# A change to a kernel

A Trainium2 kernel in raw Bass. Each change is traced through the code before it is run; then its result is given, and at the end why.

## The inputs

From the reference program:

~~~python
kernel_name = 'mk_conv_attn_hybrid_d4_conv_nhwc768_r4_3de461'
~~~

The reference program's inputs, by name, type and shape:

~~~text
x: float32 [4, 48, 48, 192]
L0_conv_rope_cos: float32 [2304, 12]
L0_conv_rope_sin: float32 [2304, 12]
L0_conv_Wq: float32 [96, 192]
L0_conv_Wk: float32 [96, 192]
L0_conv_Wv: float32 [96, 192]
L0_conv_q_bias: float32 [96]
L0_conv_v_bias: float32 [96]
L0_conv_Wp: float32 [192, 96]
L0_conv_bp: float32 [192]
L1_conv_w1: complex64 [4, 48, 48]
L1_conv_b1: complex64 [4, 48]
L1_conv_w2: complex64 [4, 48, 48]
L1_conv_b2: complex64 [4, 48]
L1_conv_Wb: float32 [192, 192]
L1_conv_bb: float32 [192]
L2_attn_Wq: float32 [192, 192]
L2_attn_bq: float32 [192]
L2_attn_Wk: float32 [192, 192]
L2_attn_bk: float32 [192]
L2_attn_Wv: float32 [192, 192]
L2_attn_bv: float32 [192]
L2_attn_Wc: float32 [192, 192]
L2_attn_bc: float32 [192]
L2_ffn_switch_w: float32 [192, 8]
L2_ffn_switch_b: float32 [8]
L2_ffn_w1: float32 [8, 192, 768]
L2_ffn_b1: float32 [8, 768]
L2_ffn_w2: float32 [8, 768, 192]
L2_ffn_b2: float32 [8, 192]
L3_attn_Wq: float32 [192, 192]
L3_attn_bq: float32 [192]
L3_attn_Wk: float32 [192, 192]
L3_attn_bk: float32 [192]
L3_attn_Wv: float32 [192, 192]
L3_attn_bv: float32 [192]
L3_ffn_weight: float32 [192, 192]
~~~

## The kernel

This version passes the check below. Parts that the changes do not touch are left out, as marked.

~~~python
import concourse.bass as bass
from concourse import mybir
from contextlib import ExitStack
F32, BF16, I32 = mybir.dt.float32, mybir.dt.bfloat16, mybir.dt.int32
ALU = mybir.AluOpType
ACT = mybir.ActivationFunctionType
X = mybir.AxisListType.X
P = 128
def allocators(nc, ctx, stage):
    ctx.enter_context(nc.cleanup_on_exit())
    def sb(name, shape, dtype):
        return ctx.enter_context(nc.sbuf_tensor(f"{stage}_{name}", shape, dtype))
    def ps(name, shape, dtype):
        return ctx.enter_context(nc.psum_tensor(f"{stage}_{name}", shape, dtype))
# ... lines 15 to 22 stand in the diff
        self.TILES = N // P
        self.CHUNKS = 6
        self.W = N // self.CHUNKS
        self.TPC = self.TILES // self.CHUNKS
        self.TURNS = 2 * self.CHUNKS
        HC = self.HC
        self.group_mean, self.identity = group_mean, identity
# ... lines 30 to 48 left out
    def each_image(self, eng, body):
        with eng.Fori(0, self.images // 2 - 1) as pair:
            for i in range(2):
                for c in range(self.CHUNKS):
                    body(pair * 2 + i, i, c, 2)
# ... lines 54 to 56 left out
    def load(self, sp, b, i, image, first=False):
# ... lines 58 to 60 left out
    def transposes(self, pe, b, i, c, first=False):
# ... lines 62 to 64 left out
        for half in range(2):
# ... lines 66 to 68 left out
            for k in range(self.TPC):
                last = nc.tensor.transpose(self.turned[half][0:HC, k * P:(k + 1) * P],
                                           self.x_in[i][:, c * self.TPC + k, half * HC:(half + 1) * HC],
                                           self.identity[:, :])
            last.then_inc(self.tr_full, 1)
    def copies(self, act, b, i, c, read=None, read_count=0):
        if read is not None and c == 0:
            act.wait_ge(read, read_count)
        for half in range(2):
            act.wait_ge(self.tr_full, b * self.TURNS + 2 * c + half + 1)
            self.nc.scalar.copy(self.xn[i][0:self.HC, half, c * self.W:(c + 1) * self.W],
# ... lines 80 to 125 left out
def rope_projections(nc, x, w_qkv, rotation, cos, sin, group_mean, ident, q_parts, k_parts, v_rows, heads, eps):
    images, N, C = x.shape
    HC = C // 2
    D = cos.shape[0]
    d = D // heads
    with ExitStack() as ctx:
        sb, ps, sem = allocators(nc, ctx, "rope")
        identity = sb("identity", [P, P], F32)
# ... lines 134 to 137 left out
        gn = GroupNorm(nc, sb, ps, sem, images, N, C, mean_matrix, identity)
        CH, W, TPC = gn.CHUNKS, gn.W, gn.TPC
# ... lines 140 to 155 left out
        def _(sp):
# ... lines 157 to 161 left out
            def body(b, i, c, following):
# ... lines 163 to 167 left out
                done = parts_out[c % 2]
                sp.dma_start(q_parts[b, 0:3, :, chunk].rearrange("s p n -> p s n"), parts[c % 2][:, 0, :, :]).then_inc(done, 16)
                sp.dma_start(q_parts[b, 3:5, :, chunk].rearrange("s p n -> p s n"), parts[c % 2][:, 0, 0:2, :]).then_inc(done, 16)
                sp.dma_start(k_parts[b, :, :, chunk].rearrange("s p n -> p s n"), parts[c % 2][:, 1, :, :]).then_inc(done, 16)
# ... lines 172 to 189 left out
        def _(pe):
            def body(b, i, c, following):
# ... lines 192 to 203 left out
                for t in range(TPC):
                    at = c * W + t * P
                    nc.tensor.matmul(v_bank[:, t, :], xn[:, 0, at:at + P], w[:, 0, 2, :], start=True, stop=False)
                    done = nc.tensor.matmul(v_bank[:, t, :], xn[0:HC, 1, at:at + P], w[0:HC, 1, 2, :],
                                            start=False, stop=True)
                done.then_inc(v_full, 1)
# ... lines 210 to 216 left out
                for r in range(2):
                    done = nc.tensor.matmul(rot_bank[0:D, r, 0:W], swap[:, :], linear[c % 2][:, r, :], start=True, stop=True)
                done.then_inc(rot_full, 1)
# ... lines 220 to 230 left out
        def _(act):
            def body(b, i, c, following):
                k = b * CH + c
                act.wait_ge(split_done, b * CH + max(c - 1, 0))
                for r in range(2):
                    act.wait_ge(qk_full, k * 2 + r + 1)
                    nc.scalar.copy(linear[c % 2][:, r, :], qk_bank[r][0:D, 0:W]).then_inc(qk_copied, 1)
# ... lines 238 to 254 left out
        def _(dve):
            def body(b, i, c, following):
# ... lines 257 to 265 left out
                nc.vector.tensor_tensor(turned_part[:, :, :], rot_bank[0:D, :, 0:W],
                                        sin_sb[:, chunk].unsqueeze(1).to_broadcast(both), ALU.mult).then_inc(rot_used, 1)
                nc.vector.tensor_tensor(value, value, cos_sb[:, chunk].unsqueeze(1).to_broadcast(both), ALU.mult)
# ... lines 269 to 291 left out
def split_terms(nc, dve, parts, value, rest):
    nc.vector.tensor_copy(parts[0], value)
    dve.drain()
    nc.vector.tensor_tensor(rest, value, parts[0], ALU.subtract)
    dve.drain()
    nc.vector.tensor_copy(parts[1], rest)
    dve.drain()
    return nc.vector.tensor_tensor(parts[2], rest, parts[1], ALU.subtract)
def softmax_heads(nc, q_parts, k_parts, q_runs, k_runs, v_rows, ident, m_rows, out_rows, N, d, scale):
    n_heads = v_rows.shape[0]
    heads = q_parts.shape[2] // d
    K = sum(n for _, n in q_runs) * d
    RUNS = len(q_runs)
    TILES = N // P
    THIRD = N // 3
    QC = THIRD // 2
    VC = THIRD // 4
    STEPS = 3 * TILES
    GROUP = 4
    PIECES = 3
    PT = TILES // PIECES
# ... lines 313 to 321 stand in the diff
        k_piece = [sb(f"k_piece{i}", [K + 3, PT * P], BF16) for i in range(PIECES)]
        v_piece = [sb(f"v_piece{i}", [P, PT, 32], F32) for i in range(PIECES)]
        q_next = [sb(f"q_next{i}", [K, N], BF16) for i in range(2)]
        k_next = [sb(f"k_next{i}", [K, N], BF16) for i in range(2)]
        probs = [sb(f"probs{i}", [P, THIRD], F32) for i in range(4)]
# ... lines 327 to 346 stand in the diff
        block = ctx.enter_context(nc.Block())
        def load_terms(eng, to, parts, runs, h, at, n, loaded):
            row = 0
            for slot, count in runs:
                eng.dma_start(to[row:row + count * d, 0:n],
                              parts[h // heads, slot:slot + count, bass.ds(h % heads * d, d), at:at + n])\
# ... lines 353 to 355 left out
        def _(sp):
            sp.dma_start(identity[:, :], ident).then_inc(ident_in, 16)
            def load_q(h, i):
                load_terms(sp, q_third[i], q_parts, q_runs, h, i * THIRD, THIRD, q_in[i])
            def load_kv(h, i):
                load_terms(sp, k_piece[i], k_parts, k_runs, h, i * PT * P, PT * P, kv_in[i])
                sp.dma_start(v_piece[i][:, :, :], v_rows[h, :, i * PT:(i + 1) * PT, :]).then_inc(kv_in[i], 16)
            def maxes_to_rows(h):
                sp.wait_ge(terms_ready, h + 1)
                sp.dma_start(m_rows[h, :, :].rearrange("t (j c) -> j t c", c=P), max_terms[:, :, :]).then_inc(maxes_out, 16)
            def load_maxes(h, i):
                sp.wait_ge(maxes_out, (h + 1) * 16)
                sp.dma_start(q_third[i][K:K + 3, :], m_rows[h, :, i * THIRD:(i + 1) * THIRD]).then_inc(maxes_in[i], 16)
# ... lines 369 to 374 left out
            with sp.Fori(0, n_heads - 1) as h:
                for i in range(2):
                    sp.wait_ge(scored, h * STEPS + (i + 1) * TILES)
                    load_q(h + 1, i)
                for i in range(PIECES - 1):
                    sp.wait_ge(valued, h * STEPS + 2 * TILES + (i + 1) * PT)
                    load_kv(h + 1, i)
                    if i == 0:
                        maxes_to_rows(h + 1)
                        for third in range(2):
                            load_maxes(h + 1, third)
                sp.wait_ge(scored, (h + 1) * STEPS)
                load_q(h + 1, 2)
                load_maxes(h + 1, 2)
                sp.wait_ge(valued, (h + 1) * STEPS)
                load_kv(h + 1, PIECES - 1)
        @block.gpsimd
        def _(pool):
            def load_next(h, i):
# ... lines 394 to 400 stand in the diff
                    if g == 0:
# ... lines 402 to 416 stand in the diff
                for i in range(2):
                    head(pair * 2 + i, i, 3)
            for following in range(3, -1, -1):
                head(n_heads - 1 - following, 1 - following % 2, following)
# ... lines 421 to 442 stand in the diff
                    pe.wait_ge(maxes_in[third], (h + 1) * 16)
                if third == 0 and t % PT == 0:
# ... lines 445 to 450 stand in the diff
                        last = nc.tensor.matmul(scores[n % 2][32 * g:32 * g + 32, c, 0:QC], k_piece[t // PT][:, at:at + 32],
                                                q_third[third][:, c * QC:(c + 1) * QC], start=True, stop=True)
                last.then_inc(scored, 1)
            def value(h, n):
# ... lines 455 to 463 stand in the diff
            def exponentials(h, i, following):
                done = 0
                def maxima(n):
                    nonlocal done
# ... lines 468 to 486 stand in the diff
                    maxima(2 * n + 1)
                if following:
                    score(h + 1, 0)
                value(h, STEPS - 2)
                value(h, STEPS - 1)
# ... lines 492 to 505 stand in the diff
        def _(dve):
# ... lines 507 to 530 stand in the diff
        def _(act):
# ... lines 532 to 539 stand in the diff
                    if n >= 4:
# ... lines 541 to 557 stand in the diff
    CH = 6
    W = N // CH
    TPC = W // P
    S = expand.shape[1]
    SW = N // S
    SPC = S // CH
    with ExitStack() as ctx:
        sb, ps, sem = allocators(nc, ctx, "attn_out")
        w = sb("w_out", [D + 1, C], F32)
        copy_rows = sb("copy_rows", [heads * S, S, D], F32)
        rows = [sb(f"rows{i}", [D + 1, N], F32) for i in range(2)]
        totals, inverse = ([sb(f"{n}{i}", [heads * S, SW], F32) for i in range(2)] for n in ("totals", "inverse"))
        residual = [sb(f"residual{i}", [P, TPC, C], F32) for i in range(2)]
        result = [sb(f"result{i}", [P, TPC, C], F32) for i in range(2)]
# ... lines 572 to 581 left out
        def each_image(eng, body):
            with eng.Fori(0, images // 2 - 1) as pair:
                for i in range(2):
                    body(pair * 2 + i, i, True)
# ... lines 586 to 597 left out
        def _(pool):
            for i in range(2):
                nc.gpsimd.memset(rows[i][D:D + 1, :], 1.0).then_inc(ones_row, 1)
                pool.wait_ge(ones_row, i + 1)
            def load_rows(b, i):
                pool.dma_start(totals[i][:, :], head_rows[bass.ds(b * heads, heads), d, :].rearrange("h (s c) -> h s c", s=S)).then_inc(rows_in[i], 16)
                for h in range(heads):
                    pool.dma_start(rows[i][h * d:(h + 1) * d, :], head_rows[b * heads + h, 0:d, :]).then_inc(rows_in[i], 16)
            def image(b, i, following):
                if following:
                    pool.wait_ge(projected, b * CH)
                    pool.nop()
# ... lines 610 to 636 left out
        def _(dve):
# ... lines 638 to 646 left out
            def image(b, i, following):
                for c in range(CH):
                    dve.wait_ge(spread, b * CH + c + 1)
                    part = rows[i][0:D, c * W:(c + 1) * W]
                    nc.vector.tensor_tensor(part, part, spread_bank[c % 2][0:D, 0:W], ALU.mult).then_inc(scaled, 1)
# ... lines 652 to 659 left out
        def _(act):
            with act.Fori(0, images) as b:
                for c in range(CH):
                    act.wait_ge(added, b * CH + c + 1)
                    act.dma_start(tokens(y, b, c), result[c % 2][:, :, :]).then_inc(stored[c % 2], 16)
            for i in range(2):
                act.wait_ge(stored[i], images * (CH // 2) * 16)
def fourier_front(nc, x, w_bias, group_mean, ident, row_dft, y, spectrum, eps):
    images, N, C = x.shape
    HC = C // 2
    TWO, OUT = row_dft.shape
    with ExitStack() as ctx:
        sb, ps, sem = allocators(nc, ctx, "fft_front")
        identity = sb("identity", [P, P], F32)
# ... lines 674 to 676 left out
        gn = GroupNorm(nc, sb, ps, sem, images, N, C, mean_matrix, identity)
        CH, W, TPC = gn.CHUNKS, gn.W, gn.TPC
# ... lines 679 to 682 left out
        result = [sb(f"result{i}", [P, TPC, C], F32) for i in range(2)]
# ... lines 684 to 716 left out
        def _(pe):
            def body(b, i, c, following):
# ... lines 719 to 722 left out
                for n in range(PAIRS):
                    for half in range(2):
                        at = c * W + n * TWO
                        done = nc.tensor.transpose(back_bank[0:TWO, n // 2, (n % 2 * 2 + half) * HC:(n % 2 * 2 + half + 1) * HC],
                                                   xn[0:HC, half, at:at + TWO], identity[0:HC, 0:HC])
                done.then_inc(back_full, 1)
# ... lines 729 to 731 left out
                for t in range(TPC):
                    at = c * W + t * P
                    nc.tensor.matmul(wide_bank[:, t, 0:C], xn[:, 0, at:at + P], w[:, 0, :], start=True, stop=False)
                    done = nc.tensor.matmul(wide_bank[:, t, 0:C], xn[0:HC, 1, at:at + P], w[0:HC, 1, :],
                                            start=False, stop=True)
                done.then_inc(biased, 1)
# ... lines 738 to 803 left out
def fourier_mix(nc, spectrum, column_dft, mix, mix_bias, column_inverse, ident, mixed):
# ... lines 805 to 810 left out
    with ExitStack() as ctx:
        sb, ps, sem = allocators(nc, ctx, "fft_mix")
        identity = sb("identity", [P, P], F32)
# ... lines 814 to 820 left out
        bank = [ps(f"bank{i}", [P, 512], F32) for i in range(4)]
# ... lines 822 to 840 left out
        def _(pe):
            pe.wait_ge(consts_in, 80)
            pe.wait_ge(negated, 1)
            with pe.Fori(0, images) as b:
# ... lines 845 to 881 left out
                for at, width in BACKS:
                    to = take()
                    pe.wait_ge(free, b * USES + 3 * GROUPS + min((at + width - 1) // (2 * C), len(TURNS) - 1) + 1)
# ... lines 885 to 888 left out
        def _(dve):
            dve.wait_ge(consts_in, 80)
            nc.vector.tensor_scalar(weights[:, :, 2, :, :], weights[:, :, 1, :, :], -1.0, None, ALU.mult).then_inc(negated, 1)
# ... lines 892 to 926 left out
def fourier_back(nc, mixed, row_inverse, x, y):
    images, N, C = x.shape
    OUT, TWO = row_inverse.shape
    TILES = N // TWO
    PAIRS = TILES // 2
    PER = 4
    DEEP = 3
    with ExitStack() as ctx:
        sb, ps, sem = allocators(nc, ctx, "fft_back")
        w = sb("row_inverse", [OUT, TWO], F32)
        rows = [sb(f"rows{i}", [OUT, PER, C], F32) for i in range(DEEP)]
        residual = [sb(f"residual{i}", [TWO, PER, C], F32) for i in range(DEEP)]
        result = [sb(f"result{i}", [TWO, PER, C], F32) for i in range(DEEP)]
        bank = [ps(f"bank{i}", [P, 2, 512], F32) for i in range(2)]
# ... lines 941 to 988 left out
    def __init__(self, nc, sb, ps, sem, N, C, identity, turned=None):
        self.nc, self.N, self.C, self.HC = nc, N, C, C // 2
        self.TILES = N // P
        self.CHUNKS = 6
        self.W = N // self.CHUNKS
        self.TPC = self.TILES // self.CHUNKS
        self.identity = identity
# ... lines 996 to 1007 left out
    def load(self, sp, b, image, first=False):
# ... lines 1009 to 1048 left out
def wide_attention(nc, x, w_qk, w_v, w_out, out_bias, ident, y, eps, scale):
    images, N, C = x.shape
    HC = C // 2
    TILES = N // P
    ROWS = N // C
    CHUNKS = [(c, min(512, N - c)) for c in range(0, N, 512)]
    TGROUPS = [(t, min(4, TILES - t)) for t in range(0, TILES, 4)]
    with ExitStack() as ctx:
        sb, ps, sem = allocators(nc, ctx, "wide")
        identity = sb("identity", [P, P], F32)
        wqk, wv = sb("wqk", [HC + 1, 2, 2, 2, P], F32), sb("wv", [HC + 1, 2, C], F32)
        wo, bo = sb("wo", [P, 4, C], F32), sb("bo", [HC, C], F32)
        ring = [ps(f"ring{i}", [P, 512], F32) for i in range(2)]
# ... lines 1062 to 1069 left out
        scores = ps("scores", [P, 5 * 512], F32)
# ... lines 1071 to 1084 left out
        OVER = C - P
# ... lines 1086 to 1119 left out
        def _(pe):
            def projections(b):
                for n in range(USES):
                    pe.wait_ge(proj_free, b * USES + max(n - 3, 0))
                    if n < QK_USES:
                        i, rest = divmod(n, 2 * ln.CHUNKS)
# ... lines 1126 to 1137 left out
            def long_part(i, c):
                at, width = CHUNKS[c]
                nc.tensor.matmul(scores[:, at:at + width], qk_t[:, 0, 0, i * P:(i + 1) * P], qk_t[:, 1, 0, at:at + width],
                                 start=True, stop=False)
            def short_parts(i):
                for c, (at, width) in enumerate(CHUNKS):
                    rows = slice(c % 2 * OVER, c % 2 * OVER + OVER)
# ... lines 1145 to 1147 left out
            def turn(b, i, g):
# ... lines 1149 to 1199 left out
        def _(act):
            with act.Fori(0, images) as b:
                ln.root(act, b)
                ln.copies(act, b, proj_full, b * USES)
                for n in range(USES):
# ... lines 1205 to 1207 left out
                    if n < QK_USES:
                        i, rest = divmod(n, 2 * ln.CHUNKS)
# ... lines 1210 to 1214 left out
                def exponentials(i):
                    act.wait_ge(shifted, b * TILES + i + 1)
                    act.wait_ge(pt_full, (b * TILES + max(i - 1, 0)) * NG)
                    act.wait_ge(scaled, b * TILES + max(i - 1, 0))
                    nc.scalar.activation(probs[i % 2][:, :], scores[:, 0:N], ACT.Exp, bias=shift[:, i % 2:i % 2 + 1],
                                         scale=scale, accum_out=total[:, i % 2:i % 2 + 1]).then_inc(exped, 1)
# ... lines 1221 to 1232 left out
        def _(dve):
# ... lines 1234 to 1251 left out
            def image(b, with_next):
# ... lines 1253 to 1264 left out
                for m in range(TILES // 3):
                    for f in range(2):
                        n = 2 * m + f
                        dve.wait_ge(out_full, b * OUTS + n + 1)
                        rows = residual[:, f, 2 * m:2 * m + 2, :].rearrange("p j c -> p (j c)")
# ... lines 1270 to 1278 left out
        self.nc, self.R, self.T, self.HC, self.identity = nc, rows, tiles, C // 2, identity
# ... lines 1280 to 1304 left out
    def normalise(self, dve, k, i, x, first=False):
# ... lines 1306 to 1315 left out
    def transposes(self, pe, k, i, first=False):
# ... lines 1317 to 1331 left out
def retention_projections(nc, x, rows, slots, top_probs, y, w_qk, w_v, ident, q_parts, k_parts, k_rows, v_rows, heads, eps):
# ... lines 1333 to 1336 left out
    TPC = N // P // CH
    W = TPC * P
    CHUNKS = images * CH
    VH = CH // 2
    with ExitStack() as ctx:
        sb, ps, sem = allocators(nc, ctx, "ret_proj")
        identity = sb("identity", [P, P], F32)
# ... lines 1344 to 1349 left out
        rest = sb("rest", [HC, 2, 2, W], F32)
# ... lines 1351 to 1511 left out
def route_tokens(nc, x, w_route, expert_code, token_row, earlier, ident, rows, slots, top_probs, capacity, eps):
    images, N, C = x.shape
    HC = C // 2
    E = w_route.shape[2]
    T = images * N // P
    CH = 6
    TPC = N // P // CH
    W = TPC * P
    CHUNKS = images * CH
    with ExitStack() as ctx:
        sb, ps, sem = allocators(nc, ctx, "route")
        identity = sb("identity", [P, P], F32)
# ... lines 1524 to 1526 left out
        before_f32, before, ones = sb("before_f32", [P, P], F32), sb("before", [P, P], BF16), sb("ones", [P, P], BF16)
        norm = TokenNorm(nc, sb, ps, sem, P, TPC, C, identity)
# ... lines 1529 to 1533 left out
        top, peak, total, prob, first = (sb(n, [P, T], F32) for n in ("top", "peak", "total", "prob", "first"))
        hot, value, mark = (sb(n, [P, E, T], F32) for n in ("hot", "value", "mark"))
        mark_bf = sb("mark_bf", [P, E, T], BF16)
        sums = [sb(f"sums{i}", [P, E, T], F32) for i in range(2)]
# ... lines 1538 to 1550 left out
        counted, count_summed, ones_set = sem("counted"), sem("count_summed"), sem("ones_set")
# ... lines 1552 to 1567 left out
        def _(sp):
# ... lines 1569 to 1581 left out
            def store(k, i):
                sp.dma_start(chunk_of(rows, k * W + E * capacity), norm.normal[i][:, :, :]).then_inc(own_rows[i], 16)
# ... lines 1584 to 1597 left out
        def _(pool):
            nc.gpsimd.memset(zeros[:, :], 0.0).then_inc(zeros_set, 1)
            pool.wait_ge(zeros_set, 1)
            nc.gpsimd.memset(ones[:, :], 1.0).then_inc(ones_set, 1)
            pool.wait_ge(ones_set, 1)
            norm.set_ones(pool)
            def keep(k, i):
                pool.wait_ge(norm.normed, k + 1)
                pool.nop()
                nc.gpsimd.tensor_copy(tokens[:, bass.ds(k * TPC, TPC), :], norm.normal[i][:, :, :]).then_inc(kept_copy, 1)
# ... lines 1608 to 1618 left out
        def _(pe):
# ... lines 1620 to 1629 left out
            pe.wait_ge(ones_set, 1)
# ... lines 1631 to 1664 left out
        def _(dve):
            def counts(compare, bits):
# ... lines 1667 to 1669 left out
                with nc.allow_low_precision("counts"):
                    nc.vector.reduce_sum(count_bf[:, :], mark[:, :, :], axis=X).then_inc(counted, 1)
            def places(n, marks):
# ... lines 1673 to 1677 left out
                now, width = 0, 1
                while width < T:
# ... lines 1680 to 1682 left out
                    now, width = 1 - now, 2 * width
# ... lines 1684 to 1759 left out
            nc.vector.tensor_tensor(rank[:, :, :], rank[:, :, :], mark[:, :, :], ALU.mult)
# ... lines 1761 to 1764 left out
            nc.vector.tensor_scalar(room[:, :], code[:, :], float(E), float(capacity), ALU.add, ALU.mult)
# ... lines 1766 to 1768 left out
            nc.vector.tensor_tensor(place[:, :, :], place[:, :, :], kept[:, :, :], ALU.mult)
            nc.vector.tensor_reduce(placed[:, :], kept[:, :, :].rearrange("p e t -> p t e"), axis=X, op=ALU.add)
            dve.drain()
            nc.vector.tensor_reduce(slot_f[:, :], place[:, :, :].rearrange("p e t -> p t e"), axis=X, op=ALU.add)
            nc.vector.tensor_scalar(placed[:, :], placed[:, :], -1.0, 1.0, ALU.mult, ALU.add)
            dve.drain()
            nc.vector.tensor_tensor(placed[:, :], placed[:, :], own_row[:, :], ALU.mult)
# ... lines 1776 to 1779 left out
def run_experts(nc, rows, w_in, b_in, w_out, b_out, ident, capacity):
    E, HC, _, F = w_in.shape
    C = 2 * HC
    OVER = C - P
    FT = F // P
    TP = 120
    TILES = capacity // TP
    CHUNKS = 3
    TPC = TILES // CHUNKS
    W = TPC * TP
    with ExitStack() as ctx:
        sb, ps, sem = allocators(nc, ctx, "experts")
        identity = sb("identity", [P, P], F32)
# ... lines 1793 to 1804 left out
        ident_in = sem("ident_in")
        tokens_in, weights_in, stored = ([sem(f"{n}{i}") for i in range(2)] for n in ("tokens_in", "weights_in", "stored"))
        tr_full, tr_copied, hid_full, hid_done, out_full, out_done = (
            sem(n) for n in ("tr_full", "tr_copied", "hid_full", "hid_done", "out_full", "out_done"))
        block = ctx.enter_context(nc.Block())
        NT, NH, NO = 2 * CHUNKS, FT * CHUNKS, 2 * CHUNKS
        WEIGHT_DMAS = 9
# ... lines 1812 to 1818 stand in the diff
                body(E - 2 + i, i, i == 0)
        def chunk_after(e, i, c):
            return (e, i, c + 1) if c + 1 < CHUNKS else (e + 1, 1 - i, 0)
        def bank_of(i, c, f):
            return hid_bank[((i * CHUNKS + c) * FT + f) % 4]
        @block.sync
        def _(sp):
# ... lines 1826 to 1829 left out
                for to, of in [(w1[i][0:HC, :, 0, :], low[:, :, 0, :]), (w1[i][HC:P, :, 0, :], high[0:P - HC, :, 0, :]),
                               (w1[i][0:P - HC, :, 1, :], low[OVER:HC, :, 1, :]), (w1[i][P - HC:P, :, 1, :], high[:, :, 1, :]),
                               (w1_over[i][OVER:P, :, :], high[HC - OVER:HC, :, 0, :]), (w1_over[i][0:OVER, :, :], low[0:OVER, :, 1, :]),
                               (b1[i][:, :], b_in[e, :, :]), (w2[i][:, :, :], w_out[e, :, :, :]),
                               (b2[i][:, :], b_out[e, :].partition_broadcast(TP))]:
                    sp.dma_start(to, of).then_inc(weights_in[i], 16)
            sp.dma_start(identity[:, :], ident).then_inc(ident_in, 16)
# ... lines 1837 to 1843 stand in the diff
                    load_tokens(e + 2, i)
                    sp.wait_ge(out_done, (e + 1) * NO)
# ... lines 1846 to 1852 stand in the diff
                    pool.dma_start(expert_rows(pair * 2 + i), results[i][:, :, :]).then_inc(stored[i], 16)
            for i in range(2):
                pool.wait_ge(stored[i], E // 2 * 16)
        @block.tensor
        def _(pe):
            def turn(e, i, g, first=False):
# ... lines 1859 to 1863 left out
                for t in range(TPC):
                    last = nc.tensor.transpose(tr_bank[part][:, t * TP:(t + 1) * TP],
                                               tokens[i][:, c * TPC + t, part * OVER:part * OVER + P], identity[0:TP, 0:TP])
# ... lines 1867 to 1893 left out
            def body(e, i, following):
                for c in range(CHUNKS):
# ... lines 1896 to 1899 left out
                    if following:
                        turn(e + 1, 1 - i, 2 * c)
# ... lines 1902 to 1904 left out
                    if following:
                        turn(e + 1, 1 - i, 2 * c + 1)
# ... lines 1907 to 1953 left out
def retention_heads(nc, q_parts, k_parts, q_runs, k_runs, v_rows, decay, out_rows, N, d):
    n_heads = v_rows.shape[0]
    heads = q_parts.shape[2] // d
    K = sum(n for _, n in q_runs) * d
    RUNS = len(q_runs)
    TILES = N // P
    HALF = N // 2
    QC = HALF // 3
    VC = HALF // 4
    STEPS = 2 * TILES
    PIECES = 3
    PT = TILES // PIECES
    with ExitStack() as ctx:
        sb, ps, sem = allocators(nc, ctx, "retention")
        table = sb("decay_table", [P, 2 * N - P], F32)
        q_half = [sb(f"q_half{i}", [K, HALF], BF16) for i in range(2)]
        k_piece = [sb(f"k_piece{i}", [K, PT * P], BF16) for i in range(PIECES)]
        v_piece = [sb(f"v_piece{i}", [P, PT, 32], F32) for i in range(PIECES)]
        weights = [sb(f"decayed{i}", [P, HALF], F32) for i in range(4)]
        third = [sb(f"third{i}", [P, QC], F32) for i in range(3)]
        scores = [ps(f"scores{i}", [P, 3, 512], F32) for i in range(2)]
        sums = [ps(f"sums{i}", [P, 512], F32) for i in range(2)]
        result = [sb(f"result{i}", [P, VC], F32) for i in range(2)]
        table_in = sem("table_in")
        q_in = [sem(f"q_in{i}") for i in range(2)]
        kv_in = [sem(f"kv_in{i}") for i in range(PIECES)]
        scored, decayed, valued = sem("scored"), sem("decayed"), sem("valued")
        third_copied, third_decayed = sem("third_copied"), sem("third_decayed")
        copied, stored = sem("copied"), [sem(f"stored{i}") for i in range(2)]
# ... lines 1983 to 1994 left out
        def _(sp):
# ... lines 1996 to 1998 left out
            def load_kv(h, i):
                load_terms(sp, k_piece[i], k_parts, k_runs, h, i * PT * P, PT * P, kv_in[i])
                sp.dma_start(v_piece[i][:, :, :], v_rows[h, :, i * PT:(i + 1) * PT, :]).then_inc(kv_in[i], 16)
            def store(h, half):
                sp.wait_ge(copied, h * 2 + half + 1)
                for g in range(4):
                    at = half * HALF + g * VC
                    sp.dma_start(out_rows[h, :, at:at + VC], result[half][32 * g:32 * g + d, :]).then_inc(stored[half], 16)
# ... lines 2007 to 2010 left out
            with sp.Fori(0, n_heads - 1) as h:
                sp.wait_ge(scored, h * STEPS + TILES)
                load_q(h + 1, 0)
                store(h, 0)
                for i in range(PIECES):
                    sp.wait_ge(valued, h * STEPS + TILES + (i + 1) * PT)
# ... lines 2017 to 2021 left out
            for half in range(2):
                sp.wait_ge(stored[half], n_heads * 64)
        @block.tensor
        def _(pe):
            def score(h, n, first):
                half, t = divmod(n, TILES)
                if n % TILES == 0:
                    pe.wait_ge(q_in[half], (h + 1) * 16 * RUNS)
                if half == 0 and t % PT == 0:
                    pe.wait_ge(kv_in[t // PT], (h + 1) * 16 * (RUNS + 1))
                if not first or n >= 2:
                    pe.wait_ge(decayed, h * STEPS + n - 1)
                    pe.wait_ge(third_copied, h * STEPS + n - 1)
                for c in range(3):
                    for g in range(4):
                        at = t % PT * P + 32 * g
                        last = nc.tensor.matmul(scores[n % 2][32 * g:32 * g + 32, c, 0:QC], k_piece[t // PT][:, at:at + 32],
                                                q_half[half][:, c * QC:(c + 1) * QC], start=True, stop=True)
                last.then_inc(scored, 1)
            def value(h, n, first=False):
                half, t = divmod(n, TILES)
                pe.wait_ge(decayed, h * STEPS + n + 1)
                pe.wait_ge(third_decayed, h * STEPS + n + 1)
                if t == 0 and not first:
                    pe.wait_ge(copied, h * 2 + half - 1)
# ... lines 2047 to 2064 left out
        def _(dve):
            def head(h, first=False):
                for n in range(STEPS):
                    dve.wait_ge(scored, h * STEPS + n + 1)
                    if not first or n >= 4:
                        dve.wait_ge(valued, h * STEPS + n - 3)
                    nc.vector.tensor_tensor(weights[n % 4][:, 0:2 * QC].rearrange("p (c q) -> p c q", c=2),
                                            scores[n % 2][:, 0:2, 0:QC],
                                            table[:, table_at(n):table_at(n) + 2 * QC].rearrange("p (c q) -> p c q", c=2),
                                            ALU.mult).then_inc(decayed, 1)
# ... lines 2075 to 2079 left out
        def _(pool):
            def head(h, first=False):
                for n in range(STEPS):
                    pool.wait_ge(third_copied, h * STEPS + n + 1)
                    if not first or n >= 4:
                        pool.wait_ge(valued, h * STEPS + n - 3)
# ... lines 2086 to 2093 left out
        def _(act):
            def copy_sums(h, half):
                act.wait_ge(valued, h * STEPS + (half + 1) * TILES)
                act.wait_ge(stored[half], h * 64)
                nc.scalar.copy(result[half][:, :], sums[half][:, 0:VC]).then_inc(copied, 1)
            def head(h, first=False):
                for n in range(STEPS):
                    act.wait_ge(scored, h * STEPS + n + 1)
                    if not first or n >= 3:
                        act.wait_ge(third_decayed, h * STEPS + n - 2)
                    nc.scalar.copy(third[n % 3][:, :], scores[n % 2][:, 2, 0:QC]).then_inc(third_copied, 1)
# ... lines 2105 to 2112 left out
def retention_output(nc, x, head_rows, k_rows, group_mean, w_t, ident, y, heads, eps):
# ... lines 2114 to 2121 left out
    TPC = HH // 2
# ... lines 2123 to 2125 left out
    with ExitStack() as ctx:
        sb, ps, sem = allocators(nc, ctx, "ret_out")
        identity = sb("identity", [P, P], F32)
        mean_matrix = sb("mean_matrix", [HC, HC], F32)
        raw, signs = sb("raw", [HC, 2, C], F32), sb("signs", [HC, 2, C], F32)
        rows = [sb(f"rows{i}", [HC, N], F32) for i in range(2)]
# ... lines 2132 to 2137 left out
        norm = TokenNorm(nc, sb, ps, sem, U, TPC, C, identity)
        bank = [ps(f"bank{i}", [P, 512], F32) for i in range(2)]
# ... lines 2140 to 2163 left out
        def _(sp):
            def load_rows(b, rh):
                image_rows = head_rows[bass.ds(b * heads, heads), :, :].rearrange("h r n -> (h r) n")
                sp.dma_start(rows[rh][:, :], image_rows[rh * HC:(rh + 1) * HC, :]).then_inc(rows_in[rh], 16)
# ... lines 2168 to 2195 left out
        def _(pool):
            def add_keys(b, rh):
                pool.wait_ge(rows_in[rh], (b + 1) * 32)
                nc.gpsimd.tensor_tensor(rows[rh][:, :], rows[rh][:, :], keys[rh][:, :], ALU.add).then_inc(keyed, 1)
# ... lines 2200 to 2206 left out
        def _(pe):
            def group(rhs, count):
# ... lines 2209 to 2344 left out
def dit_blocks(nc, x, first, fourier, wide, experts, retention, sign_w, tables, out):
# ... lines 2346 to 2351 left out
    D = heads * d
# ... lines 2353 to 2368 left out
    E = experts["w_in"].shape[0]
    T = images * N // P
    capacity = int(1.25 * images * N / E)
    rows = scratch("expert_rows", (E * capacity + images * N, C))
# ... lines 2373 to 2419 left out
def kernel(**inputs):
# ... lines 2421 to 2427 left out
    E = given["L2_ffn_w1"].shape[0]
# ... lines 2429 to 2450 left out
    first = {"w_qkv": np.stack([by_halves(g("Wq").T, g("q_bias")), by_halves(g("Wk").T), by_halves(g("Wv").T, g("v_bias"))], 2),
             "cos": np.tile(g("rope_cos").T, (8, 1)), "sin": np.tile(g("rope_sin").T, (8, 1)),
             "w_out": np.concatenate([g("Wp").T, g("bp")[None]])}
# ... lines 2454 to 2489 left out
    result = run_bass_kernel_spmd(nc, [arrays], core_ids=[0])
    return result.results[0]["out"].reshape(B, H, W, C)
~~~

## The check

Each version is built for the chip and then run in the instruction-level simulator with its race detector on. The run must end, and the outputs must be finite and agree with the reference within bounds. A version can fail by a data race, a semaphore race, a deadlock, NaN or inf, wrong values, a read of memory that it has not written, or a refusal by the build. The simulator fills memory that was never written with NaN and refuses most reads of bytes that still belong to an earlier tile.

## Change 1, to the kernel above

~~~diff
--- before.py
+++ after.py
@@ -15,8 +15,6 @@
     def sem(name):
         return nc.alloc_semaphore(f"{stage}_{name}")
     return sb, ps, sem
-def hinted(nc, eng, start, end):
-    return nc.Fori(start, end, engines=bass.OrderedEngineSet([eng.engine]), hint_back_edge=True)
 class GroupNorm:
     def __init__(self, nc, sb, ps, sem, images, N, C, group_mean, identity):
         self.nc, self.images, self.N, self.HC = nc, images, N, C // 2
@@ -313,9 +311,11 @@
     CHUNKS = [(c, min(512, N - c)) for c in range(0, N, 512)]
     NC = len(CHUNKS)
     MAXES = TILES * NC
-    AHEAD = 23
-    TURN = STEPS - 14
-    RING = MAXES + 1
+    AHEAD = MAXES // 3
+    TURN = STEPS - STEPS // 3
+    TOP_STEP = TURN + 3
+    DEEP = 3
+    LONG = 10
     with ExitStack() as ctx:
         sb, ps, sem = allocators(nc, ctx, "softmax")
         q_third = [sb(f"q_third{i}", [K + 3, THIRD], BF16) for i in range(3)]
@@ -327,20 +327,22 @@
         identity = sb("identity", [P, P], F32)
         part_max = sb("part_max", [P, TILES, NC], F32)
         row_max = sb("row_max", [P, TILES], F32)
-        neg_max = sb("neg_max", [TILES, P], F32)
+        tops, one = sb("tops", [TILES, P], F32), sb("one", [TILES, P], F32)
         rest = sb("rest", [TILES, P], F32)
         max_terms = sb("max_terms", [TILES, 3, P], BF16)
         result = [sb(f"result{i}", [P, VC], F32) for i in range(2)]
         scores = [ps(f"scores{i}", [P, 2, 512], F32) for i in range(2)]
-        sums = [ps(f"sums{i}", [P, 512], F32) for i in range(2)]
-        ring = [ps(f"ring{i}", [P, 512], F32) for i in range(2)]
+        sums = ps("sums", [P, 512], F32)
+        ring = [ps(f"ring{i}", [P, 512], F32) for i in range(DEEP)]
+        turned_top = scores[TOP_STEP % 2][0:TILES, 1, QC:QC + P]
         ident_in = sem("ident_in")
         q_in = [sem(f"q_in{i}") for i in range(3)]
         kv_in = [sem(f"kv_in{i}") for i in range(PIECES)]
         next_in = [sem(f"next_in{i}") for i in range(2)]
         scored, exped, valued = sem("scored"), sem("exped"), sem("valued")
         ring_full, ring_free = sem("ring_full"), sem("ring_free")
-        row_ready, terms_ready = sem("row_ready"), sem("terms_ready")
+        row_ready, top_turned, top_copied = sem("row_ready"), sem("top_turned"), sem("top_copied")
+        term_made, terms_ready = sem("term_made"), sem("terms_ready")
         maxes_out = sem("maxes_out")
         maxes_in = [sem(f"maxes_in{i}") for i in range(3)]
         copied, stored, ones_set = sem("copied"), sem("stored"), sem("ones_set")
@@ -394,7 +396,9 @@
                 load_terms(pool, q_next[i], q_parts, q_runs, h, 0, N, next_in[i])
                 load_terms(pool, k_next[i], k_parts, k_runs, h, 0, N, next_in[i])
             for i in range(PIECES):
-                pool.memset(k_piece[i][K:K + 3, :], 1.0).then_inc(ones_set, 1)
+                pool.memset(k_piece[i][K:K + 3, :], -1.0).then_inc(ones_set, 1)
+            pool.memset(one[:, :], 1.0).then_inc(ones_set, 1)
+            pool.wait_ge(ones_set, PIECES + 1)
             def store_sums(h, third):
                 for g in range(4):
                     at = third * THIRD + g * VC
@@ -402,15 +406,29 @@
                         pool.wait_ge(copied, h * 3 + third + 1)
                     pool.dma_start(out_rows[h, :, at:at + VC], result[third % 2][32 * g:32 * g + d + 1, :])\
                         .then_inc(stored, 16)
+            def top_terms(h):
+                pool.wait_ge(top_copied, h + 1)
+                pool.wait_ge(maxes_out, h * 16)
+                nc.gpsimd.tensor_tensor(max_terms[:, 0, :], tops[:, :], one[:, :], ALU.mult).then_inc(term_made, 1)
+                pool.wait_ge(term_made, h * 3 + 1)
+                nc.gpsimd.tensor_tensor(rest[:, :], tops[:, :], max_terms[:, 0, :], ALU.subtract).then_inc(term_made, 1)
+                pool.wait_ge(term_made, h * 3 + 2)
+                nc.gpsimd.tensor_tensor(max_terms[:, 1, :], rest[:, :], one[:, :], ALU.mult).then_inc(term_made, 1)
+                pool.wait_ge(term_made, h * 3 + 3)
+                nc.gpsimd.tensor_tensor(max_terms[:, 2, :], rest[:, :], max_terms[:, 1, :], ALU.subtract)\
+                  .then_inc(terms_ready, 1)
             def head(h, i, following):
                 store_sums(h, 0)
                 store_sums(h, 1)
+                if following:
+                    top_terms(h + 1)
                 if following > 2:
-                    pool.wait_ge(ring_full, (h + 1) * RING + MAXES)
+                    pool.wait_ge(ring_full, (h + 2) * MAXES)
                     load_next(h + 3, 1 - i)
                 store_sums(h, 2)
             for i in range(2):
                 load_next(i, i)
+            top_terms(0)
             pool.wait_ge(ring_full, MAXES)
             load_next(2, 0)
             with pool.Fori(0, n_heads // 2 - 2) as pair:
@@ -421,22 +439,22 @@
             pool.wait_ge(stored, n_heads * 192)
         @block.tensor
         def _(pe):
-            def max_chunk(h, i, m):
+            def max_chunk(h, i, m, first=False):
                 j, c = divmod(m, NC)
                 at, width = CHUNKS[c]
                 if m == 0:
                     pe.wait_ge(next_in[i], (h - i + 2) * 16 * RUNS)
-                pe.wait_ge(ring_free, h * RING + max(m - 1, 0))
+                if not first or m >= DEEP:
+                    pe.wait_ge(ring_free, h * MAXES + m - DEEP + 1)
                 for g in range(4):
                     rows = j * P + 32 * g
-                    last = nc.tensor.matmul(ring[m % 2][32 * g:32 * g + 32, 0:width], q_next[i][:, rows:rows + 32],
+                    last = nc.tensor.matmul(ring[m % DEEP][32 * g:32 * g + 32, 0:width], q_next[i][:, rows:rows + 32],
                                             k_next[i][:, at:at + width], start=True, stop=True)
                 last.then_inc(ring_full, 1)
-            def max_transpose(h):
-                pe.wait_ge(ring_free, h * RING + MAXES - 1)
+            def turn_top(h):
                 pe.wait_ge(row_ready, h + 1)
-                nc.tensor.transpose(ring[MAXES % 2][0:TILES, 0:P], row_max[:, :], identity[:, :]).then_inc(ring_full, 1)
-            def score(h, n, first=False):
+                nc.tensor.transpose(turned_top, row_max[:, :], identity[:, :]).then_inc(top_turned, 1)
+            def score(h, n, first=False, last_head=False):
                 third, t = divmod(n, TILES)
                 if t == 0:
                     pe.wait_ge(q_in[third], (h + 1) * 16 * RUNS)
@@ -445,6 +463,8 @@
                     pe.wait_ge(kv_in[t // PT], (h + 1) * 16 * (RUNS + 1))
                 if n or not first:
                     pe.wait_ge(exped, h * STEPS + n - 1)
+                if n == TOP_STEP + 2 and not last_head:
+                    pe.wait_ge(top_copied, h + 2)
                 for c in range(2):
                     for g in range(4):
                         at = t % PT * P + 32 * g
@@ -455,9 +475,9 @@
                 third, t = divmod(n, TILES)
                 pe.wait_ge(exped, h * STEPS + n + 1)
                 if t == 0:
-                    pe.wait_ge(copied, h * 3 + max(third - 1, 0))
+                    pe.wait_ge(copied, h * 3 + third)
                 for g in range(4):
-                    last = nc.tensor.matmul(sums[third % 2][32 * g:32 * g + 32, 0:VC], v_piece[t // PT][:, t % PT, :],
+                    last = nc.tensor.matmul(sums[32 * g:32 * g + 32, 0:VC], v_piece[t // PT][:, t % PT, :],
                                             probs[n % 4][:, g * VC:(g + 1) * VC],
                                             start=(t == 0), stop=(t == TILES - 1))
                 last.then_inc(valued, 1)
@@ -468,19 +488,17 @@
                     turn, steps = 2 * TURN, 2 * STEPS
                     share = AHEAD + (MAXES - AHEAD) * (n + 1) // turn if n < turn else MAXES + AHEAD * (n + 1 - turn) // (steps - turn)
                     while following and done < min(share, MAXES if following == 1 else MAXES + AHEAD):
-                        if done == MAXES:
-                            max_transpose(h + 1)
                         if done < MAXES:
                             max_chunk(h + 1, 1 - i, done)
                         else:
                             max_chunk(h + 2, i, done - MAXES)
                         done += 1
-                    if following == 1 and done == MAXES and n == turn:
-                        max_transpose(h + 1)
                 done = AHEAD
                 for n in range(STEPS):
                     if n:
-                        score(h, n)
+                        score(h, n, last_head=not following)
+                    if n == TOP_STEP and following:
+                        turn_top(h + 1)
                     maxima(2 * n)
                     if n >= 2:
                         value(h, n - 2)
@@ -492,14 +510,15 @@
             pe.wait_ge(ident_in, 16)
             pe.wait_ge(ones_set, PIECES)
             for m in range(MAXES):
-                max_chunk(0, 0, m)
-            max_transpose(0)
+                max_chunk(0, 0, m, first=True)
+            turn_top(0)
             for m in range(AHEAD):
                 max_chunk(1, 1, m)
+            pe.wait_ge(top_copied, 1)
             score(0, 0, first=True)
-            with pe.Fori(0, n_heads // 2 - 1) as pair:
-                for i in range(2):
-                    exponentials(pair * 2 + i, i, 2)
+            with pe.Fori(0, (n_heads - 2) // LONG) as run:
+                for i in range(LONG):
+                    exponentials(run * LONG + i, i % 2, 2)
             exponentials(n_heads - 2, 0, 1)
             exponentials(n_heads - 1, 1, 0)
         @block.vector
@@ -507,24 +526,13 @@
             def maxima(h):
                 for m in range(MAXES):
                     j, c = divmod(m, NC)
-                    dve.wait_ge(ring_full, h * RING + m + 1)
-                    nc.vector.reduce_max(part_max[:, j, c:c + 1], ring[m % 2][:, 0:CHUNKS[c][1]], axis=X)\
+                    dve.wait_ge(ring_full, h * MAXES + m + 1)
+                    nc.vector.reduce_max(part_max[:, j, c:c + 1], ring[m % DEEP][:, 0:CHUNKS[c][1]], axis=X)\
                       .then_inc(ring_free, 1)
-                dve.wait_ge(ring_free, h * RING + MAXES)
+                dve.wait_ge(ring_free, (h + 1) * MAXES)
+                dve.wait_ge(top_turned, h)
                 nc.vector.reduce_max(row_max[:, :], part_max[:, :, :], axis=X).then_inc(row_ready, 1)
-                dve.wait_ge(ring_full, h * RING + RING)
-                dve.wait_ge(maxes_out, h * 16)
-                nc.vector.tensor_scalar(neg_max[:, :], ring[MAXES % 2][0:TILES, 0:P], -1.0, None, ALU.mult)\
-                  .then_inc(ring_free, 1)
-                dve.drain()
-                nc.vector.tensor_copy(max_terms[:, 0, :], neg_max[:, :])
-                dve.drain()
-                nc.vector.tensor_tensor(rest[:, :], neg_max[:, :], max_terms[:, 0, :], ALU.subtract)
-                dve.drain()
-                nc.vector.tensor_copy(max_terms[:, 1, :], rest[:, :])
-                dve.drain()
-                nc.vector.tensor_tensor(max_terms[:, 2, :], rest[:, :], max_terms[:, 1, :], ALU.subtract)\
-                  .then_inc(terms_ready, 1)
+                dve.wait_ge(row_ready, h + 1)
             with dve.Fori(0, n_heads) as h:
                 maxima(h)
         @block.scalar
@@ -532,8 +540,12 @@
             def copy_sums(h, third):
                 act.wait_ge(valued, h * STEPS + (third + 1) * TILES)
                 act.wait_ge(stored, h * 192 + (128 if third == 2 else 0))
-                nc.scalar.copy(result[third % 2][:, :], sums[third % 2][:, 0:VC]).then_inc(copied, 1)
-            def exponentials(h, first, last):
+                nc.scalar.copy(result[third % 2][:, :], sums[:, 0:VC]).then_inc(copied, 1)
+            def copy_top(h):
+                act.wait_ge(top_turned, h + 1)
+                act.wait_ge(terms_ready, h)
+                nc.scalar.copy(tops[:, :], turned_top).then_inc(top_copied, 1)
+            def exponentials(h, first, last, last_head=False):
                 for n in range(STEPS):
                     third, t = divmod(n, TILES)
                     act.wait_ge(scored, h * STEPS + n + 1)
@@ -541,17 +553,24 @@
                         act.wait_ge(valued, h * STEPS + n - 3)
                     else:
                         act.wait_ge(valued, h * STEPS)
+                    if n == TOP_STEP and not last_head:
+                        act.wait_ge(top_turned, h + 2)
                     nc.scalar.activation(probs[n % 4][:, :].rearrange("p (c q) -> p c q", c=2),
                                          scores[n % 2][:, :, 0:QC], ACT.Exp, scale=scale).then_inc(exped, 1)
+                    if n == TOP_STEP and not last_head:
+                        copy_top(h + 1)
                     if t == 1 and third:
                         copy_sums(h, third - 1)
                     elif t == 1 and not first:
                         copy_sums(h - 1, 2)
                 if last:
                     copy_sums(h, 2)
-            with act.Fori(0, n_heads // GROUP) as group:
+            copy_top(0)
+            with act.Fori(0, n_heads // GROUP - 1) as group:
                 for i in range(GROUP):
                     exponentials(group * GROUP + i, i == 0, i == GROUP - 1)
+            for i in range(GROUP):
+                exponentials(n_heads - GROUP + i, i == 0, i == GROUP - 1, i == GROUP - 1)
 def attention_output(nc, x, head_rows, w_out, expand, y, heads, d):
     images, N, C = x.shape
     D = heads * d
@@ -1812,7 +1831,7 @@
         def expert_rows(e):
             return rows[bass.ds(e * capacity, capacity), :].rearrange("(t p) c -> p t c", p=TP)
         def each_expert(eng, body):
-            with hinted(nc, eng, 0, E // 2 - 1) as pair:
+            with eng.Fori(0, E // 2 - 1) as pair:
                 for i in range(2):
                     body(pair * 2 + i, i, True)
             for i in range(2):
@@ -1837,7 +1856,7 @@
             for i in range(2):
                 load_tokens(i, i)
                 load_weights(i, i)
-            with hinted(nc, sp, 0, E // 2 - 1) as pair:
+            with sp.Fori(0, E // 2 - 1) as pair:
                 for i in range(2):
                     e = pair * 2 + i
                     sp.wait_ge(tr_full, (e + 1) * NT)
@@ -1846,7 +1865,7 @@
                     load_weights(e + 2, i)
         @block.gpsimd
         def _(pool):
-            with hinted(nc, pool, 0, E // 2) as pair:
+            with pool.Fori(0, E // 2) as pair:
                 for i in range(2):
                     pool.wait_ge(out_done, (pair * 2 + i + 1) * NO)
                     pool.nop()
~~~

### Trace

1. Hunks in order.
- `hinted` is deleted.
- Softmax constants: `AHEAD`, `TURN`, `TOP_STEP`, `DEEP`, `LONG`; `RING` is removed.
- Buffers: `neg_max` becomes `tops` and `one`; `sums` drops to one bank; `ring` grows to three; `turned_top` lies inside `scores`. New semaphores are `top_turned`, `top_copied` and `term_made`.
- Pool: the memset becomes -1.0, `one` is filled, `top_terms` is added, and the `ring_full` wait is renumbered.
- PE: `ring_free` waits, `turn_top`, a `top_copied` wait in `score`, the `copied` wait in `value`, and the loop of `LONG` heads.
- DVE: only the maxima remain.
- ACT: `copy_top`, the `top_turned` wait, and the last group peeled.
- Experts: three loops use plain `Fori`.

2. Sizes. Old `AHEAD = 23`, TILES divisible by 6 and 3, and the five-bank wide scores all fit N = 2304: TILES 18, THIRD 768, QC 384, VC 192, STEPS 54, NC 5, MAXES 90. New AHEAD is 30, TURN 36, TOP_STEP 39. `turned_top` is `scores[1][0:18, 1, 384:512]`, ending exactly at the bank's 512 columns. PSUM banks: scores 4, sums 1, ring 3, in all 8 of 8. SBUF grows by about 512 bytes, so no sum is needed.

3. Ring of three. Chunk m of head h waits `ring_free` >= 90h + m - 2, so the reduction of chunk m-3 is done. 90 % 3 = 0, so the next head's chunk 0 takes ring[0], last used by chunk 87; its wait of 90(h+1) - 2 covers that reduction. In head 0, `first=True` skips the wait for m = 0, 1, 2, and m = 3 waits for 1. The middle chunk 45 waits for 43, so chunk 42 is read. This closes.

4. Are all chunks of head h+1 issued before `turn_top(h+1)`? Call 71, at n = 35, gives share 30 + 60*72//72 = 90. Call 77 gives 90 + 30*6//36 = 95, so five chunks of head h+2 precede the transpose. Chunk 4 of them needs 90(h+2) + 2, which requires DVE to have entered head h+2. DVE gets there after `wait_ge(top_turned, h+1)` for its row maximum of head h+1, met by the previous head's transpose. It needs top_turned h+2 only at the end of head h+2's 90 chunks. There is no cycle. Call 107 gives 120 = MAXES + AHEAD, matching `done = AHEAD` in the next head. With following 1 the cap is 90, with 0 nothing is issued.

5. DVE buffers. `row_max` is rewritten for head h after `top_turned` >= h, so the transposes of heads 0..h-1 have read it. `part_max` is read after its own `ring_free` reaches 90(h+1), and rewritten after `row_ready` h+1. The removed drains went with the removed split chain. Both same-engine hazards have real waits, as the Trainium skill's VectorE page requires for a read after write.

6. Can ACT and PE meet in the bank of `turned_top`? The Trainium skill's PSUM page makes bank and quadrant the unit, not the address.
- `score(39)` waits exped 54h + 38, so exp 37 has left scores[1]; the transpose follows on the same in-order engine.
- ACT at n = 39 waits `top_turned` h+2 before its activation, so it does not read during the transpose. `copy_top(h+1)` then reads on the same engine.
- `score(41)` is the next writer of scores[1]. It waits exped 54h + 40 and `top_copied` h+2.
- No partial sum is open: every score matmul is start and stop, so a bit clear by the transpose harms nothing.
- Prologue: `turn_top(0)` follows row_ready 1, `copy_top(0)` follows top_turned 1, and PE waits top_copied 1 before `score(0, 0)`.
- Last head: PE skips through `last_head=not following`, ACT through the peeled i = 3.
This closes.

7. Single `sums` bank. `value(h, 18)` waits copied 3h + 1. That copy comes in ACT after exp 19, which needs scored 54h + 20 and valued 54h + 16; PE has issued score 19 and value 15 before. The copy needs valued 54h + 18, and value 17 is issued at n = 19, before value 18 at n = 20. Third 2 repeats this at 36 and 37. `value(h+1, 0)` waits copied 3(h+1): inside a group that copy follows exp 1 of head h+1, whose score 1 precedes value 0; at a group end it follows exp 53, after PE has values 52 and 53 available. No deadlock, and read and write never overlap.

8. Result stores. `copy_sums(h, 0)` waits stored 192h, needing Pool's `store_sums(h-1, 2)`. Pool stands before it at `top_terms(h)` (top_copied h+1, step 39 of head h-1) and ring_full 90(h+1), both met in head h-1. `copy_sums(h, 2)` needs 192h + 128, and Pool queues thirds 0 and 1 before `top_terms`. The order closes.

9. Pool split. `tops` is written by ACT and read after top_copied h+1. Each dependent step waits term_made 3h+1, 3h+2, 3h+3; three increments per head match. `max_terms` overwrite waits maxes_out 16h, the DMA of head h-1. That DMA waited terms_ready h, so `rest` is free too. `copy_top(h)` waits terms_ready h before replacing `tops`. `one` is memset and waited at ones_set 4. All Pool operands are in SBUF and none in PSUM, legal by the PSUM page's rule.

10. Does PE's unchanged `wait_ge(ones_set, PIECES)` stay sound with a fourth increment? The increments come from Pool instructions issued in order, and the Trainium skill calls its queue strict FIFO; the fourth memset is last. It does not separately state that Pool completions are ordered, so a small doubt stays, although the three large memsets on 3 partitions precede a small one.

11. Values. The old product was 1.0 times the terms of -max; now it is -1.0 times the terms of +max. The three bf16 terms still sum to the maximum, with the sign exact. Both sides flip together.

12. SP order. `maxes_to_rows(h+1)` waits terms_ready h+2, after valued 54h + 42. Pool makes those terms after step 39 and the store of third 1; maxes_out 16(h+1) was earned one head before. `score(h+1, 0)` comes after step 53. No cycle. Pool's `load_next(h+3)` waits ring_full 90(h+2), all of head h+1's reads of that buffer.

13. Head coverage. `(n_heads - 2) // 10` runs of ten plus two tails cover all heads only if n_heads - 2 is a multiple of 10. The eightfold cosine table gives 8 heads per image. Capacity 1.25*images*2304/E must cut into tiles of 120 in three chunks; images 4 with E 8 gives 1440 = 12 tiles. Then n_heads is 32 and 3 runs cover 30. The image count itself is the 4 of `x` in the printed input list. Ten is even, so `i % 2` keeps buffer parity. ACT covers 28 + 4 heads.

14. Experts. Bounds and bodies stay the same; only the loop hint goes, and the three printed uses of `hinted` are all replaced.

15. Weighing. No fault follows from the printed lines. The riskiest new access is the transpose into the live scores bank, closed by ACT's `act.wait_ge(top_turned, h + 2)` and PE's `pe.wait_ge(top_copied, h + 2)`. Residual risks are the head count against `LONG` and the partial `ones_set` wait. The forecast is a pass.

Verdict before the run: it passes the check (chance of passing: 84 in 100).

### Result

The version passed the check. It also gave the right result on a Trainium2 chip.

## Why change 1 passed

A near version failed with a data race:

~~~text
PsumBankConflict: PSUM bank conflict (core 0): Activation READ(softmax_scores1) and the earlier PE WRITE(softmax_scores1) both use PSUM bank 3, partitions 0-31, and nothing orders them: the earlier instruction is PE instruction #1650 and engine Activation is only synchronized with PE instructions through #1649.
[cut]
~~~

From that version to this one:

~~~diff
--- before.py
+++ after.py
@@ -328,5 +328,5 @@
         part_max = sb("part_max", [P, TILES, NC], F32)
         row_max = sb("row_max", [P, TILES], F32)
-        tops = sb("tops", [TILES, P], F32)
+        tops, one = sb("tops", [TILES, P], F32), sb("one", [TILES, P], F32)
         rest = sb("rest", [TILES, P], F32)
         max_terms = sb("max_terms", [TILES, 3, P], BF16)
@@ -398,4 +398,6 @@
             for i in range(PIECES):
                 pool.memset(k_piece[i][K:K + 3, :], -1.0).then_inc(ones_set, 1)
+            pool.memset(one[:, :], 1.0).then_inc(ones_set, 1)
+            pool.wait_ge(ones_set, PIECES + 1)
             def store_sums(h, third):
                 for g in range(4):
@@ -408,11 +410,9 @@
                 pool.wait_ge(top_copied, h + 1)
                 pool.wait_ge(maxes_out, h * 16)
-                pool.nop()
-                nc.gpsimd.tensor_copy(max_terms[:, 0, :], tops[:, :]).then_inc(term_made, 1)
+                nc.gpsimd.tensor_tensor(max_terms[:, 0, :], tops[:, :], one[:, :], ALU.mult).then_inc(term_made, 1)
                 pool.wait_ge(term_made, h * 3 + 1)
                 nc.gpsimd.tensor_tensor(rest[:, :], tops[:, :], max_terms[:, 0, :], ALU.subtract).then_inc(term_made, 1)
                 pool.wait_ge(term_made, h * 3 + 2)
-                pool.nop()
-                nc.gpsimd.tensor_copy(max_terms[:, 1, :], rest[:, :]).then_inc(term_made, 1)
+                nc.gpsimd.tensor_tensor(max_terms[:, 1, :], rest[:, :], one[:, :], ALU.mult).then_inc(term_made, 1)
                 pool.wait_ge(term_made, h * 3 + 3)
                 nc.gpsimd.tensor_tensor(max_terms[:, 2, :], rest[:, :], max_terms[:, 1, :], ALU.subtract)\
@@ -515,4 +515,5 @@
             for m in range(AHEAD):
                 max_chunk(1, 1, m)
+            pe.wait_ge(top_copied, 1)
             score(0, 0, first=True)
             with pe.Fori(0, (n_heads - 2) // LONG) as run:
@@ -553,4 +554,6 @@
                     else:
                         act.wait_ge(valued, h * STEPS)
+                    if n == TOP_STEP and not last_head:
+                        act.wait_ge(top_turned, h + 2)
                     nc.scalar.activation(probs[n % 4][:, :].rearrange("p (c q) -> p c q", c=2),
                                          scores[n % 2][:, :, 0:QC], ACT.Exp, scale=scale).then_inc(exped, 1)
~~~

The weak point is the transpose of `row_max` into `turned_top`, columns 384 to 511 of the second bank of `scores[1]`. At `TOP_STEP` (39), PE issues `score(h, 39)` and then `turn_top(h + 1)`. `scored` is raised by the last score matmul, before the transpose, so a wait on `scored` alone lets the exponential read the bank while PE may still write it. Disjoint columns do not help: the Trainium skill's PSUM page forbids two engines in one bank and quadrant at once.

The passing version has `act.wait_ge(top_turned, h + 2)` before that activation. The near version lacked it. It also lacked `pe.wait_ge(top_copied, 1)` before `score(0, 0)` and made two Pool terms with `tensor_copy`, but neither orders an Activation read after the transpose that comes just before it. Its message reports an Activation read of `softmax_scores1` in bank 3, partitions 0-31, ordered only through PE #1649 and not #1650. Likely #1649 is the last score matmul and #1650 the transpose: bank 3 is the second bank of `scores[1]`, and 18 rows lie in partitions 0-31.

On the other side, `score(h, 39)` waits `exped` 54h + 38, so exponential 37 has left the bank before the transpose. `score(h, 41)` waits `top_copied` h + 2, so `copy_top` has finished before PE writes it again.

The trace in hindsight. The forecast was right. Step 6 decided it: it treated bank and quadrant as the unit and named the wait on `top_turned` before the activation, the line whose absence the message reports. Step 10's doubt about `ones_set` closes in the code: `score(0, 0)` waits `maxes_in`, which follows `maxes_out`, `terms_ready` and Pool's own `pool.wait_ge(ones_set, PIECES + 1)`. Step 13 inferred 4 images, 8 experts and 32 heads; the pass supports full head coverage but does not print the count. The chip result was also right.

To carry over. When a second PE write is put, before the read, into free columns of a PSUM bank and quadrant that another engine reads, check that the reader is ordered after that write, for example by a wait for its own increment or a later matmul's, since the earlier matmul's increment does not cover it.
